# A change to a kernel

A Trainium2 kernel in raw Bass. Each change is traced through the code before it is run; then its result is given, and at the end why.

## The inputs

From the reference program:

~~~python
kernel_name = 'mk_seq_preln_d2_jaxref_r8_a4e663'
~~~

The reference program's inputs, by name, type and shape:

~~~text
L0_attn_x: float32 [4, 512, 512]
L0_attn_attn_qkvw: float32 [512, 1536]
L0_attn_attn_qkvb: float32 [1536]
L0_attn_attn_ow: float32 [512, 512]
L0_attn_attn_ob: float32 [512]
L0_ffn_q_scales: float32 [512, 16]
L0_ffn_q_vals: int32 [512, 16, 32]
L0_ffn_bias: float32 [512]
L1_attn_wq: float32 [512, 512]
L1_attn_wk: float32 [512, 512]
L1_attn_wv: float32 [512, 512]
L1_attn_wo: float32 [512, 512]
L1_ffn_k0: bool [512, 512]
L1_ffn_s0: float32 []
L1_ffn_k1: bool [512, 512]
L1_ffn_s1: float32 []
L1_ffn_k2: bool [512, 512]
L1_ffn_s2: float32 []
~~~

## The kernel

This version passes the check below. Parts that the changes do not touch are left out, as marked.

~~~python
from contextlib import ExitStack
import numpy as np
import concourse.bass as bass
from concourse import mybir
B, T, C = 4, 512, 512
HEADS = 32
HD = C // HEADS
P = 128
KT = C // P
QT = T // P
TILES = B * QT
GROUPS = B * KT
GH = P // HD
QH = 4
PARTS = 3
NEG = -1e30
SCALE = HD ** -0.5
EPS = 1e-5
EXC = round(C * 0.8)
INH = 0.8 / (1.0 - 0.8)
Q_BLOCKS = (0, 1, 2, 0, 1, 0)
K_BLOCKS = (0, 0, 0, 1, 1, 2)
QK_ROWS = HD * len(Q_BLOCKS)
MAX_ROWS = QK_ROWS + PARTS
ALU = mybir.AluOpType
ACT = mybir.ActivationFunctionType
# ... lines 27 to 31 left out
AX_X = mybir.AxisListType.X
IDENT, MASK_S, MASK_ST = 0, P, 2 * P
COS, SIN, NSIN = 3 * P, 3 * P + QT, 3 * P + 2 * QT
SGN_MUL, SGN_ADD = 3 * P + 3 * QT, 3 * P + 3 * QT + KT
CONSTS = 3 * P + 3 * QT + 2 * KT
def table_of_constants():
# ... lines 38 to 48 left out
    c[:, SGN_ADD:SGN_ADD + KT] = -w
    return c
def wait(eng, sem, value):
    if not (isinstance(value, int) and value <= 0):
        eng.wait_ge(sem, value)
def gated_wait(dve, gate, sem, value):
    dve.wait_ge(sem, value)
    dve.memset(gate[:, :], 0.0)
class Memory:
    def __init__(self, nc, ctx, tag):
        self.nc, self.ctx, self.tag, self.sems = nc, ctx, tag, []
    def sb(self, name, shape, dt=F32):
        return self.ctx.enter_context(self.nc.sbuf_tensor(f"{self.tag}_{name}", shape, dt))
    def bank(self, name):
        return self.ctx.enter_context(self.nc.psum_tensor(f"{self.tag}_{name}", [P, 512], F32))
    def sem(self, name):
        s = self.ctx.enter_context(self.nc.semaphore(f"{self.tag}_{name}"))
        self.sems.append(s)
        return s
    def clear_sems(self):
        with self.nc.Block() as block:
            @block.sync
            def _(sp):
                for s in self.sems:
                    sp.sem_clear(s)
def three_pass(pe, out, lhs_hi, lhs_lo, rhs_hi, rhs_lo, first, last):
    pe.matmul(out, lhs_hi, rhs_hi, start=first, stop=False)
    pe.matmul(out, lhs_hi, rhs_lo, start=False, stop=False)
    return pe.matmul(out, lhs_lo, rhs_hi, start=False, stop=last)
def over_batches(eng, tile):
    for qt in range(QT):
        tile(0, qt, True, True)
    with eng.Fori(1, B - 1) as b:
        for qt in range(QT):
            tile(b, qt, True, True)
    for qt in range(QT):
        tile(B - 1, qt, qt < QT - 1, qt < QT - 2)
def pre_phase(nc, layer, io, X, V, parts_dram, const):
    rope = layer == 1
    W3 = 3 * C
    with ExitStack() as ctx:
        m = Memory(nc, ctx, f"pre{layer}")
        w_raw = m.sb("w_raw", [P, 2, W3])
        w_hi = m.sb("w_hi", [P, KT, W3], F32R)
        w_lo = m.sb("w_lo", [P, KT, W3], F32R)
        bias = None if rope else m.sb("bias", [P, W3])
        eps = m.sb("eps", [P, 1])
        gate = m.sb("gate", [P, 1])
# ... lines 97 to 106 left out
        parts = m.sb("parts", [P, 2, 2, PARTS, KT, 2 * P], BF16)
        xT_bank = m.bank("xT")
        out_bank = [m.bank(n) for n in ("q", "k", "v")]
        qkT_bank = [m.bank("qT"), m.bank("kT")]
        w_in = [m.sem(f"w_in{i}") for i in range(2)]
        bias_in, x_in = m.sem("bias_in"), m.sem("x_in")
# ... lines 113 to 125 left out
        def xtile(j):
            return X[:, bass.ds(j * C, C)]
        def vslice(b, kt):
            return V[:, bass.ds(b * (QT * C), QT * C)].rearrange("p (g k c) -> p g k c", g=KT, k=QT)[:, :, kt, :]
        with nc.Block() as block:
            @block.sync
            def _(sp):
                if layer == 0:
                    sp.dma_start(X[:, 0:QT * C].rearrange("p (t c) -> p t c", t=QT), x_dram[0]).then_inc(x_in, 16)
                for k in range(KT):
                    if k >= 2:
                        sp.wait_ge(w_lo_done, k - 1)
                    if rope:
                        for n, name in enumerate(("L1_attn_wq", "L1_attn_wk", "L1_attn_wv")):
                            sp.dma_start(w_raw[:, k % 2, n * C:(n + 1) * C], io[name][k * P:(k + 1) * P, :])\
                              .then_inc(w_in[k % 2], 16)
                    else:
                        sp.dma_start(w_raw[:, k % 2, :], io["L0_attn_attn_qkvw"][k * P:(k + 1) * P, :])\
                          .then_inc(w_in[k % 2], 16)
                if not rope:
                    sp.dma_start(bias[:, :], io["L0_attn_attn_qkvb"].to_broadcast([P, W3])).then_inc(bias_in, 16)
                    for b in range(1, B):
                        sp.wait_ge(x_in, 16 * b)
                        sp.dma_start(X[:, b * QT * C:(b + 1) * QT * C].rearrange("p (t c) -> p t c", t=QT),
                                     x_dram[b]).then_inc(x_in, 16)
                with sp.Fori(0, B) as b:
                    for pair in range(2):
                        for n in range(2):
                            sp.wait_ge(l_done[n], 4 * b + 2 * pair + 2)
                            for part in range(PARTS):
                                dst = parts_dram[bass.ds(4 * b, KT), n, part, :, pair * 256:pair * 256 + 256]
                                sp.dma_start(dst.rearrange("g p t -> p g t"), parts[:, pair, n, part, :, :])\
                                  .then_inc(parts_out[pair], 16)
                for pair in range(2):
                    sp.wait_ge(parts_out[pair], B * 96)
            @block.scalar
            def _(act):
                def ln_std(j, par):
                    act.wait_ge(ln_step, 3 * j + 2)
                    act.activation(std[:, par, :], mean_var[:, par, 1:2], ACT.Sqrt, bias=eps[:, 0:1])\
                       .then_inc(std_done, 1)
                def x_high(j, par):
                    act.wait_ge(xT_done, j + 1)
                    act.activation(xT_hi[:, par, :], xT_bank[:, :], ACT.Copy).then_inc(xh_done, 1)
                def tile(b, kt, xt, ln):
                    j = 4 * b + kt
                    if xt:
                        x_high(j + 1, (kt + 1) % 2)
                    if rope:
                        for n in range(2):
                            act.wait_ge(mm_done[n], j + 1)
                            act.activation(turned[:, n, :], out_bank[n][:, :], ACT.Copy,
                                           scale=const[:, COS + kt:COS + kt + 1]).then_inc(turn_done[n], 1)
                    if ln:
                        ln_std(j + 2, kt % 2)
                    if rope:
                        act.wait_ge(mm_done[2], j + 1)
                        act.activation(vslice(b, kt), out_bank[2][:, :].rearrange("p (g c) -> p g c", g=KT), ACT.Copy)\
                           .then_inc(ev_done[2], 1)
                    pair, at = kt // 2, kt % 2 * P
                    for n in range(2):
                        act.wait_ge(qkT_done[n], j + 1)
                        if kt % 2 == 0:
                            wait(act, parts_out[pair], 96 * b)
                        act.activation(parts[:, pair, n, 0, :, at:at + P],
                                       qkT_bank[n][:, :].rearrange("p (g t) -> p g t", g=KT), ACT.Copy)\
                           .then_inc(h_done[n], 1)
                        act.wait_ge(r_done[n], j + 1)
                        act.activation(parts[:, pair, n, 1, :, at:at + P],
                                       rest[:, n, :].rearrange("p (g t) -> p g t", g=KT), ACT.Copy)\
                           .then_inc(m_done[n], 1)
                act.wait_ge(eps_set, 1)
                ln_std(0, 0)
                ln_std(1, 1)
                for k in range(KT):
                    act.wait_ge(w_in[k % 2], (48 if rope else 16) * (k // 2 + 1))
                    act.activation(w_hi[:, k, :], w_raw[:, k % 2, :], ACT.Copy).then_inc(w_hi_done, 1)
                x_high(0, 0)
                over_batches(act, tile)
            @block.vector
            def _(dve):
                dve.memset(eps[:, :], EPS).then_inc(eps_set, 1)
                def ln(j, par, batch):
                    if layer == 0:
                        gated_wait(dve, gate, x_in, 16 * (batch + 1))
                    dve.bn_stats(stats[:, par, :], xtile(j)).then_inc(ln_step, 1)
# ... lines 212 to 215 left out
                    dve.wait_ge(ln_step, 3 * j + 3)
                    wait(dve, xT_done, j - 1)
                    dve.tensor_scalar(xn[:, par, :], xtile(j), mean_var[:, par, 0:1], rstd[:, par, 0:1],
                                      ALU.subtract, ALU.mult).then_inc(xn_done, 1)
                def x_low(j, par):
                    dve.wait_ge(xh_done, j + 1)
                    dve.tensor_tensor(xT_lo[:, par, :], xT_bank[:, :], xT_hi[:, par, :], ALU.subtract)\
                       .then_inc(xl_done, 1)
                def evacuate(b, kt, n):
# ... lines 225 to 231 left out
                    elif not rope:
                        dve.tensor_tensor(qk[:, n, par, :], out_bank[n][:, :], bias[:, n * C:(n + 1) * C], ALU.add)\
                           .then_inc(ev_done[n], 1)
                    else:
                        dve.wait_ge(turn_done[n], j + 1)
                        x = out_bank[n][:, :].rearrange("p (i e) -> p e i", e=2)
# ... lines 238 to 276 left out
            def _(pe):
                ident = const[:, IDENT:IDENT + P]
                def x_transpose(j, par):
                    pe.wait_ge(xn_done, j + 1)
                    wait(pe, xl_done, j)
                    for k in range(KT):
                        t = pe.transpose(xT_bank[:, k * P:(k + 1) * P], xn[:, par, k * P:(k + 1) * P], ident)
                    t.then_inc(xT_done, 1)
                def project(j, par, n):
                    wait(pe, ev_done[n], j)
                    for k in range(KT):
                        mm = three_pass(pe, out_bank[n][:, :], xT_hi[:, par, k * P:(k + 1) * P],
                                        xT_lo[:, par, k * P:(k + 1) * P], w_hi[:, k, n * C:(n + 1) * C],
                                        w_lo[:, k, n * C:(n + 1) * C], k == 0, k == KT - 1)
                    mm.then_inc(mm_done[n], 1)
                def qk_transpose(j, par, n):
                    pe.wait_ge(ev_done[n], j + 1)
                    wait(pe, r_done[n], j)
                    for g in range(KT):
                        t = pe.transpose(qkT_bank[n][:, g * P:(g + 1) * P], qk[:, n, par, g * P:(g + 1) * P], ident)
                    t.then_inc(qkT_done[n], 1)
                def tile(b, kt, next_x, _):
                    j, par = 4 * b + kt, kt % 2
                    if next_x:
                        x_transpose(j + 1, 1 - par)
                    pe.wait_ge(xl_done, j + 1)
                    project(j, par, 0)
                    project(j, par, 1)
                    qk_transpose(j, par, 0)
                    project(j, par, 2)
                    qk_transpose(j, par, 1)
                x_transpose(0, 0)
                pe.wait_ge(w_lo_done, KT)
                over_batches(pe, tile)
        m.clear_sems()
def attention_phase(nc, layer, heads, parts_dram, const):
    causal = layer == 1
    STEPS = 2 * QT
    SPAN = 1 if causal else 2
    with ExitStack() as stack:
        m = Memory(nc, stack, f"att{layer}")
        q_rows = m.sb("q_rows", [P, 4, QH, T], BF16)
        k_rows = m.sb("k_rows", [P, 4, QH, T], BF16)
        v_group = m.sb("v_group", [P, 2, QT, GH, 2 * HD])
        probs = m.sb("probs", [P, 2, QH, T])
        row_max = m.sb("row_max", [P, 2, QT, QH])
        max_rest = m.sb("max_rest", [P, QT, QH])
        zeros = m.sb("zeros", [P, QT, QH])
        max_parts = m.sb("max_parts", [P, QT, PARTS, QH], BF16)
        max_rows = m.sb("max_rows", [PARTS * QH, 2, T], BF16)
        sums = m.sb("sums", [P, QT, QH])
        o_rows = m.sb("o_rows", [P, T])
        identb = m.sb("identb", [P, P], BF16)
        maskb = m.sb("maskb", [P, 2, P], BF16)
        s_banks = stack.enter_context(nc.psum_tensor(f"att{layer}_s", [P, QT, 512], F32))
        st_bank = [m.bank(f"st{i}") for i in range(2)]
        o_bank = m.bank("o")
        t_bank = m.bank("t")
        t_half = t_bank[:, :].bitcast(BF16)
        consts_set, ones_set = m.sem("consts_set"), m.sem("ones_set")
        qk_in = [m.sem(f"qk_in{i}") for i in range(4)]
        s_tile, s_max = m.sem("s_tile"), m.sem("s_max")
        part_step, parts_ready, maxT_done = m.sem("part_step"), m.sem("parts_ready"), m.sem("maxT_done")
        max_copied = m.sem("max_copied")
        max_in = [m.sem(f"max_in{i}") for i in range(2)]
        st_tile, exp_done, pv_done = m.sem("st_tile"), m.sem("exp_done"), m.sem("pv_done")
        v_ready, o_copied, oT_done = m.sem("v_ready"), m.sem("o_copied"), m.sem("oT_done")
        sums_done, ctx_done = m.sem("sums_done"), m.sem("ctx_done")
        QK_DMAS = 2 * len(Q_BLOCKS)
        def loads(t, par):
            return 8 * QK_DMAS * (t - par) + 16 * QK_DMAS
        with nc.Block() as block:
            def over_groups(eng, group, head, tail):
                for t in range(head):
                    group(t, t % 2)
                pairs = (GROUPS - head - tail) // 2
                with eng.Fori(0, pairs) as i:
                    group(2 * i + head, head % 2)
                    group(2 * i + head + 1, (head + 1) % 2)
                for t in range(head + 2 * pairs, GROUPS):
                    group(t, t % 2)
            @block.sync
            def _(sp):
                def load(t, par, quad):
                    buf = 2 * par + quad
                    for rows, n, blocks in ((q_rows, 0, Q_BLOCKS), (k_rows, 1, K_BLOCKS)):
                        for i, part in enumerate(blocks):
                            src = parts_dram[bass.ds(t, 1), n, part, quad * 64:quad * 64 + 64, :]
                            sp.dma_start(rows[i * HD:(i + 1) * HD, buf, :, :],
                                         src.rearrange("o (h d) t -> d (o h) t", d=HD)).then_inc(qk_in[buf], 16)
                def place_max(v, par, quad):
                    sp.wait_ge(max_copied, v + 1)
                    for part in range(PARTS):
                        sp.dma_start(q_rows[QK_ROWS + part:QK_ROWS + part + 1, 2 * par + quad, :, :],
                                     max_rows[part * QH:(part + 1) * QH, quad, :]).then_inc(max_in[quad], 16)
                def group(t, par):
                    static = isinstance(t, int)
                    place_max(2 * t + 1, par, 1)
                    if not static or t + 2 < GROUPS:
                        sp.wait_ge(st_tile, 16 * (2 * t + 1))
                        load(t + 2, par, 0)
                    if not static or t + 1 < GROUPS:
                        place_max(2 * t + 2, 1 - par, 0)
                    if not static or t + 2 < GROUPS:
                        sp.wait_ge(st_tile, 16 * (2 * t + 2))
                        load(t + 2, par, 1)
                for t in range(2):
                    for quad in range(2):
                        load(t, t, quad)
                place_max(0, 0, 0)
                over_groups(sp, group, 1, 3)
            @block.gpsimd
            def _(pool):
                for par in range(2):
                    pool.memset(v_group[:, par, :, :, :], 1.0).then_inc(ones_set, 1)
                for buf in range(4):
                    pool.wait_ge(ones_set, 2 + buf)
                    pool.memset(k_rows[QK_ROWS:MAX_ROWS, buf, :, :], -1.0).then_inc(ones_set, 1)
                pool.wait_ge(ones_set, 6)
                pool.memset(zeros[:, :, :], 0.0).then_inc(ones_set, 1)
                pool.wait_ge(ones_set, 7)
                def max_split(v, quad):
                    pool.wait_ge(s_max, 16 * (v + 1))
                    wait(pool, maxT_done, v)
                    pool.tensor_tensor(max_parts[:, :, 0, :], row_max[:, quad, :, :], zeros[:, :, :], ALU.add)\
                        .then_inc(part_step, 1)
                    pool.wait_ge(part_step, 3 * v + 1)
                    pool.tensor_tensor(max_rest[:, :, :], row_max[:, quad, :, :], max_parts[:, :, 0, :], ALU.subtract)\
                        .then_inc(part_step, 1)
                    pool.wait_ge(part_step, 3 * v + 2)
                    pool.tensor_tensor(max_parts[:, :, 1, :], max_rest[:, :, :], zeros[:, :, :], ALU.add)\
                        .then_inc(part_step, 1)
                    pool.wait_ge(part_step, 3 * v + 3)
                    pool.tensor_tensor(max_parts[:, :, 2, :], max_rest[:, :, :], max_parts[:, :, 1, :], ALU.subtract)\
                        .then_inc(parts_ready, 1)
                def group(t, par):
                    wait(pool, pv_done, STEPS * (t - 1))
                    src = heads[:, bass.ds(t * C, C)].rearrange("p (k h d) -> p k h d", k=QT, h=GH)
                    for k in range(QT):
                        copy = pool.tensor_copy(v_group[:, par, k, :, 0:HD], src[:, k, :, :])
                    copy.then_inc(v_ready, 1)
                    if not isinstance(t, int) or t + 1 < GROUPS:
                        max_split(2 * t + 2, 0)
                        max_split(2 * t + 3, 1)
                max_split(0, 0)
                max_split(1, 1)
                over_groups(pool, group, 3, 1)
            @block.vector
            def _(dve):
                dve.tensor_copy(identb[:, :], const[:, IDENT:IDENT + P]).then_inc(consts_set, 1)
                dve.tensor_copy(maskb[:, :, :], const[:, MASK_S:MASK_S + 2 * P].rearrange("p (a c) -> p a c", a=2))\
                   .then_inc(consts_set, 1)
                def head_max(v, quad, h):
                    for qt in range(0, QT, SPAN):
                        n = (qt + 1) * P if causal else T
                        dve.wait_ge(s_tile, 16 * v + 4 * h + qt + SPAN)
                        dve.reduce_max(row_max[:, quad, qt:qt + SPAN, h:h + 1], s_banks[:, qt:qt + SPAN, 0:n], AX_X)\
                           .then_inc(s_max, SPAN)
                def normalize(v, t, quad):
                    dve.wait_ge(oT_done, v + 1)
                    o = t_bank[:, :].rearrange("p (q h d) -> p q h d", q=QT, h=QH)
                    dve.reciprocal(sums[:, :, :], o[:, :, :, HD]).then_inc(sums_done, 1)
                    dve.wait_ge(sums_done, v + 1)
                    dst = heads[:, bass.ds(t * C, C)].rearrange("p (q c) -> p q c", q=QT)
                    dst = dst[:, :, quad * 64:quad * 64 + 64].rearrange("p q (h d) -> p q h d", h=QH)
                    inv = sums[:, :, :].unsqueeze(3).to_broadcast([P, QT, QH, HD])
                    dve.tensor_tensor(dst, o[:, :, :, 0:HD], inv, ALU.mult).then_inc(ctx_done, 1)
                def group(t, par):
                    static = isinstance(t, int)
                    for s in range(STEPS):
                        if not static or t + 1 < GROUPS:
                            head_max(2 * t + 2 + s // QH, s // QH, s % QH)
                        if s == 2 and not (static and t == 0):
                            normalize(2 * t - 1, t - 1, 1)
                        if s == 6:
                            normalize(2 * t, t, 0)
                for s in range(STEPS):
                    head_max(s // QH, s // QH, s % QH)
                over_groups(dve, group, 1, 1)
                normalize(2 * GROUPS - 1, GROUPS - 1, 1)
            @block.scalar
            def _(act):
                def copy_max(v, quad):
                    act.wait_ge(maxT_done, v + 1)
                    act.activation(max_rows[:, quad, :], t_half[0:PARTS * QH, 0:T], ACT.Copy).then_inc(max_copied, 1)
                def copy_out(v, step):
                    act.wait_ge(pv_done, step + 1)
                    act.activation(o_rows[:, :], o_bank[:, :], ACT.Copy).then_inc(o_copied, 1)
                def group(t, par):
                    first = isinstance(t, int) and t == 0
                    last = isinstance(t, int) and t + 1 == GROUPS
                    for s in range(STEPS):
                        k = s % QT
                        q0 = k * P if causal else 0
                        for h in range(QH):
                            act.wait_ge(st_tile, 4 * STEPS * t + 4 * s + h + 1)
                            act.activation(probs[:, s % 2, h, q0:T], st_bank[h % 2][:, q0:T], ACT.Exp, scale=SCALE)\
                               .then_inc(exp_done, 1)
                            if s == 1 and h == 0 and not first:
                                copy_out(2 * t - 1, STEPS * t - 1)
                            if s == 2 and h == 0:
                                copy_max(2 * t + 1, 1)
                            if s == 5 and h == 0:
                                copy_out(2 * t, STEPS * t + 3)
                            if s == 6 and h == 0 and not last:
                                copy_max(2 * t + 2, 0)
                copy_max(0, 0)
                over_groups(act, group, 1, 1)
                copy_out(2 * GROUPS - 1, STEPS * GROUPS - 1)
            @block.tensor
            def _(pe):
                pe.wait_ge(consts_set, 2)
                pe.wait_ge(ones_set, 6)
                def score_tile(v, buf, h, qt):
                    n = (qt + 1) * P if causal else T
                    wait(pe, s_max, 16 * v + 4 * h + qt - qt % SPAN + SPAN - QT)
                    mm = pe.matmul(s_banks[:, qt, 0:n], q_rows[0:QK_ROWS, buf, h, qt * P:(qt + 1) * P],
                                   k_rows[0:QK_ROWS, buf, h, 0:n], start=True, stop=not causal)
                    if causal:
                        mm = pe.matmul(s_banks[:, qt, n - P:n], identb[:, :], maskb[:, 0, :], start=False, stop=True)
                    mm.then_inc(s_tile, 1)
                def shifted_tile(t, s, buf, h):
                    k = s % QT
                    q0 = k * P if causal else 0
                    wait(pe, exp_done, 4 * STEPS * t + 4 * s + h - 1)
                    mm = pe.matmul(st_bank[h % 2][:, q0:T], k_rows[0:MAX_ROWS, buf, h, k * P:(k + 1) * P],
                                   q_rows[0:MAX_ROWS, buf, h, q0:T], start=True, stop=not causal)
                    if causal:
                        mm = pe.matmul(st_bank[h % 2][:, q0:q0 + P], identb[:, :], maskb[:, 1, :], start=False, stop=True)
                    mm.then_inc(st_tile, 1)
                def weigh(t, par, s):
                    k = s % QT
                    q0 = k * P if causal else 0
                    step = STEPS * t + s
                    if k == 0:
                        wait(pe, o_copied, 2 * t + s // QT)
                        pe.wait_ge(v_ready, t + 1)
                    pe.wait_ge(exp_done, 4 * step + 4)
                    for h in range(QH):
                        mm = pe.matmul(o_bank[32 * h:32 * h + 32, q0:T], v_group[:, par, k, s // QT * QH + h, :],
                                       probs[:, s % 2, h, q0:T], start=(k == 0), stop=(k == QT - 1))
                    mm.then_inc(pv_done, 1)
                def max_transpose(v):
                    pe.wait_ge(parts_ready, v + 1)
                    wait(pe, max_copied, v)
                    wait(pe, ctx_done, v - 2)
                    for qt in range(QT):
                        t = pe.transpose(t_half[0:PARTS * QH, qt * P:(qt + 1) * P],
                                         max_parts[:, qt, :, :], identb[:, :])
                    t.then_inc(maxT_done, 1)
                def out_transpose(v, maxima):
                    pe.wait_ge(o_copied, v + 1)
                    pe.wait_ge(max_copied, maxima)
                    wait(pe, ctx_done, v)
                    for qt in range(QT):
                        t = pe.transpose(t_bank[:, qt * P:(qt + 1) * P], o_rows[:, qt * P:(qt + 1) * P],
                                         const[:, IDENT:IDENT + P])
                    t.then_inc(oT_done, 1)
                def group(t, par):
                    first = isinstance(t, int) and t == 0
                    last = isinstance(t, int) and t + 1 == GROUPS
                    for s in range(STEPS):
                        quad = s // QT
                        if s % QT == 0:
                            if not last:
                                pe.wait_ge(qk_in[2 * (1 - par) + quad], loads(t + 1, 1 - par))
                            pe.wait_ge(max_in[quad], 16 * PARTS * (t + 1))
                        shifted_tile(t, s, 2 * par + quad, 0)
                        shifted_tile(t, s, 2 * par + quad, 1)
                        if not last:
                            for r in range(QT):
                                score_tile(2 * t + 2 + quad, 2 * (1 - par) + quad, s % QT, r)
                        shifted_tile(t, s, 2 * par + quad, 2)
                        shifted_tile(t, s, 2 * par + quad, 3)
                        if s > 0:
                            weigh(t, par, s - 1)
                        elif not first:
                            weigh(t - 1, 1 - par, STEPS - 1)
                        if s == 1:
                            max_transpose(2 * t + 1)
                        if s == 2 and not first:
                            out_transpose(2 * t - 1, 2 * t + 2)
                        if s == 5 and not last:
                            max_transpose(2 * t + 2)
                        if s == 6:
                            out_transpose(2 * t, 2 * t + 2 if last else 2 * t + 3)
                for quad in range(2):
                    pe.wait_ge(qk_in[quad], loads(0, 0))
                    for h in range(QH):
                        for qt in range(QT):
                            score_tile(quad, quad, h, qt)
                max_transpose(0)
                over_groups(pe, group, 1, 1)
                weigh(GROUPS - 1, 1, STEPS - 1)
                out_transpose(2 * GROUPS - 1, 2 * GROUPS)
        m.clear_sems()
def fetch_outputs(sp, heads, a_tile, b, qt, a_in, aT_done):
    j = QT * b + qt
    wait(sp, aT_done, j - 1)
    src = heads[:, bass.ds(b * (QT * C), QT * C)].rearrange("p (g q c) -> p g q c", g=KT, q=QT)[:, :, qt, :]
    sp.dma_start(a_tile[:, qt % 2, :].rearrange("p (g c) -> p g c", g=KT), src).then_inc(a_in[qt % 2], 16)
def outputs_in(b, qt):
    return 16 * (b * (QT // 2) + qt // 2 + 1)
def low_part(dve, out, bank, high):
    return dve.tensor_tensor(out, bank, high, ALU.subtract)
def post0_phase(nc, io, X, heads, const):
    with ExitStack() as stack:
        m = Memory(nc, stack, "post0")
        wo_raw = m.sb("wo_raw", [P, KT, C])
        codes = m.sb("codes", [P, KT, C], I32)
        scales = m.sb("scales", [P, KT, C])
        wf_raw = m.sb("wf_raw", [P, KT, C])
        w_hi = m.sb("w_hi", [P, 2, KT, C], F32R)
        w_lo = m.sb("w_lo", [P, 2, KT, C], F32R)
        bias = m.sb("bias", [P, 2, C])
        eps = m.sb("eps", [P, 1])
        gate = m.sb("gate", [P, 1])
        a_tile = m.sb("a_tile", [P, 2, C])
        aT_hi = m.sb("aT_hi", [P, 2, C], F32R)
        aT_lo = m.sb("aT_lo", [P, 2, C], F32R)
        xT_hi = m.sb("xT_hi", [P, 2, C], F32R)
        xT_lo = m.sb("xT_lo", [P, 2, C], F32R)
        xn = m.sb("xn", [P, 2, C])
        stats = m.sb("stats", [P, 6])
        mean_var = m.sb("mean_var", [P, 2])
        std = m.sb("std", [P, 1])
        rstd = m.sb("rstd", [P, 1])
        aT_bank, xT_bank = m.bank("aT"), m.bank("xT")
        o_bank = [m.bank(f"o{i}") for i in range(2)]
        f_bank = [m.bank(f"f{i}") for i in range(2)]
        w_in = [m.sem(f"w_in{i}") for i in range(2)]
        bias_in, eps_set, dequant = m.sem("bias_in"), m.sem("eps_set"), m.sem("dequant")
        w_hi_done, w_lo_done = m.sem("w_hi_done"), m.sem("w_lo_done")
        a_in = [m.sem(f"a_in{i}") for i in range(2)]
        aT_done, ah_done, al_done = m.sem("aT_done"), m.sem("ah_done"), m.sem("al_done")
        xT_done, xh_done, xl_done = m.sem("xT_done"), m.sem("xh_done"), m.sem("xl_done")
        o_done, f_done = m.sem("o_done"), m.sem("f_done")
        add_step, ln_step, std_done, xn_done = m.sem("add_step"), m.sem("ln_step"), m.sem("std_done"), m.sem("xn_done")
        o_read, f_read, x_final = m.sem("o_read"), m.sem("f_read"), m.sem("x_final")
        def xtile(j):
            return X[:, bass.ds(j * C, C)]
        with nc.Block() as block:
            @block.sync
            def _(sp):
                fetch_outputs(sp, heads, a_tile, 0, 0, a_in, aT_done)
                fetch_outputs(sp, heads, a_tile, 0, 1, a_in, aT_done)
                sp.dma_start(wo_raw[:, :, :], io["L0_attn_attn_ow"].rearrange("(k p) n -> p k n", p=P)).then_inc(w_in[0], 16)
                sp.dma_start(codes[:, :, :], io["L0_ffn_q_vals"].rearrange("(k p) n -> p k n", p=P)).then_inc(w_in[1], 16)
                for k in range(KT):
                    for s in range(4):
                        sp.dma_start(scales[32 * s:32 * s + 32, k, :],
                                     io["L0_ffn_q_scales"][4 * k + s:4 * k + s + 1, :].to_broadcast([32, C]))\
                          .then_inc(w_in[1], 16)
                sp.dma_start(bias[:, 0, :], io["L0_attn_attn_ob"].to_broadcast([P, C])).then_inc(bias_in, 16)
                sp.dma_start(bias[:, 1, :], io["L0_ffn_bias"].to_broadcast([P, C])).then_inc(bias_in, 16)
                def tile(b, qt, one, two):
                    if two:
                        fetch_outputs(sp, heads, a_tile, b + (qt + 2) // QT, (qt + 2) % QT, a_in, aT_done)
                over_batches(sp, tile)
            @block.scalar
            def _(act):
                def high(out, bank, ready, j, done):
                    act.wait_ge(ready, j + 1)
                    act.activation(out, bank, ACT.Copy).then_inc(done, 1)
                def ln_std(j):
                    act.wait_ge(ln_step, 3 * j + 2)
                    act.activation(std[:, :], mean_var[:, 1:2], ACT.Sqrt, bias=eps[:, 0:1]).then_inc(std_done, 1)
                def tile(b, qt, one, two):
                    j, par = QT * b + qt, qt % 2
                    high(xT_hi[:, par, :], xT_bank[:, :], xT_done, j, xh_done)
                    if two:
                        high(aT_hi[:, par, :], aT_bank[:, :], aT_done, j + 2, ah_done)
                    if one:
                        ln_std(j + 1)
                act.wait_ge(w_in[0], 16)
                act.activation(w_hi[:, 0, :, :], wo_raw[:, :, :], ACT.Copy).then_inc(w_hi_done, 1)
                act.wait_ge(eps_set, 1)
                high(aT_hi[:, 0, :], aT_bank[:, :], aT_done, 0, ah_done)
                high(aT_hi[:, 1, :], aT_bank[:, :], aT_done, 1, ah_done)
                act.wait_ge(dequant, 2)
                act.activation(w_hi[:, 1, :, :], wf_raw[:, :, :], ACT.Copy).then_inc(w_hi_done, 1)
                ln_std(0)
                over_batches(act, tile)
            @block.vector
            def _(dve):
                dve.memset(eps[:, :], EPS).then_inc(eps_set, 1)
                def low(out, bank, hi, ready, j, done):
                    dve.wait_ge(ready, j + 1)
                    low_part(dve, out, bank, hi).then_inc(done, 1)
                def attended(j, par):
                    dve.wait_ge(o_done, j + 1)
# ... lines 668 to 676 left out
                    dve.wait_ge(ln_step, 3 * j + 3)
                    wait(dve, xT_done, j - 1)
                    dve.tensor_scalar(xn[:, par, :], xtile(j), mean_var[:, 0:1], rstd[:, 0:1],
                                      ALU.subtract, ALU.mult).then_inc(xn_done, 1)
                def final(j, par):
                    dve.wait_ge(f_done, j + 1)
                    dve.tensor_tensor(xtile(j), f_bank[par][:, :], xtile(j), ALU.add).then_inc(f_read, 1)
                    dve.wait_ge(f_read, j + 1)
                    dve.tensor_tensor(xtile(j), xtile(j), bias[:, 1, :], ALU.add).then_inc(x_final, 1)
                def tile(b, qt, one, two):
                    j, par = QT * b + qt, qt % 2
                    low(xT_lo[:, par, :], xT_bank[:, :], xT_hi[:, par, :], xh_done, j, xl_done)
                    if one:
                        attended(j + 1, 1 - par)
                    if two:
                        low(aT_lo[:, par, :], aT_bank[:, :], aT_hi[:, par, :], ah_done, j + 2, al_done)
                    final(j, par)
# ... lines 694 to 707 left out
            def _(pe):
                ident = const[:, IDENT:IDENT + P]
                def a_transpose(b, qt):
                    wait(pe, al_done, QT * b + qt)
                    pe.wait_ge(a_in[qt % 2], outputs_in(b, qt))
                    for g in range(KT):
                        t = pe.transpose(aT_bank[:, g * P:(g + 1) * P], a_tile[:, qt % 2, g * P:(g + 1) * P], ident)
                    t.then_inc(aT_done, 1)
                def product(bank, hi, lo, w, done):
                    for k in range(KT):
                        mm = three_pass(pe, bank[:, :], hi[:, k * P:(k + 1) * P], lo[:, k * P:(k + 1) * P],
                                        w_hi[:, w, k, :], w_lo[:, w, k, :], k == 0, k == KT - 1)
                    mm.then_inc(done, 1)
                def attended(j, par):
                    pe.wait_ge(al_done, j + 1)
                    wait(pe, o_read, j - 1)
                    product(o_bank[par], aT_hi[:, par, :], aT_lo[:, par, :], 0, o_done)
                def tile(b, qt, one, two):
                    j, par = QT * b + qt, qt % 2
                    pe.wait_ge(xn_done, j + 1)
                    wait(pe, xl_done, j)
                    for k in range(KT):
                        t = pe.transpose(xT_bank[:, k * P:(k + 1) * P], xn[:, par, k * P:(k + 1) * P], ident)
                    t.then_inc(xT_done, 1)
                    if one:
                        attended(j + 1, 1 - par)
                    if two:
                        a_transpose(b + (qt + 2) // QT, (qt + 2) % QT)
                    pe.wait_ge(xl_done, j + 1)
                    wait(pe, f_read, j - 1)
                    product(f_bank[par], xT_hi[:, par, :], xT_lo[:, par, :], 1, f_done)
                a_transpose(0, 0)
                pe.wait_ge(w_lo_done, 1)
                attended(0, 0)
                a_transpose(0, 1)
                pe.wait_ge(w_lo_done, 2)
                over_batches(pe, tile)
        m.clear_sems()
def post1_phase(nc, io, X, heads, const, out):
    with ExitStack() as stack:
        m = Memory(nc, stack, "post1")
        wo_raw = m.sb("wo_raw", [P, KT, C])
        bits = m.sb("bits", [P, 3, KT, C], U8)
# ... lines 751 to 767 left out
        rstd = m.sb("rstd", [P, 1])
        aT_bank = m.bank("aT")
        xT_bank = [m.bank(f"xT{i}") for i in range(2)]
        o_bank = [m.bank(f"o{i}") for i in range(2)]
        h_bank = [m.bank(f"h{i}") for i in range(2)]
        w_in = [m.sem(f"w_in{i}") for i in range(3)]
        eps_set, s_ready, signs_done = m.sem("eps_set"), m.sem("s_ready"), m.sem("signs_done")
# ... lines 775 to 782 left out
        BANKS = 3 * QT
        def xtile(j):
            return X[:, bass.ds(j * C, C)]
        with nc.Block() as block:
            def over(eng, batch):
                batch(0, True)
                with eng.Fori(1, B - 1) as b:
                    batch(b, True)
                batch(B - 1, False)
            @block.sync
            def _(sp):
                fetch_outputs(sp, heads, a_tile, 0, 0, a_in, aT_done)
                fetch_outputs(sp, heads, a_tile, 0, 1, a_in, aT_done)
                sp.dma_start(wo_raw[:, :, :], io["L1_attn_wo"].rearrange("(k p) n -> p k n", p=P)).then_inc(w_in[0], 16)
                for n in range(3):
                    sp.dma_start(bits[:, n, :, :], io[f"L1_ffn_k{n}"].rearrange("(k p) n -> p k n", p=P))\
                      .then_inc(w_in[1], 16)
                    sp.dma_start(s_in[:, n:n + 1], io[f"L1_ffn_s{n}"].to_broadcast([P, 1])).then_inc(w_in[2], 16)
                for qt in range(2, QT):
                    fetch_outputs(sp, heads, a_tile, 0, qt, a_in, aT_done)
                def batch(b, more):
                    if more:
                        for qt in range(QT):
                            fetch_outputs(sp, heads, a_tile, b + 1, qt, a_in, aT_done)
                    sp.wait_ge(x_final, QT * b + QT)
                    sp.dma_start(out[bass.ds(b, 1)].rearrange("o (t p) c -> p (o t) c", p=P),
                                 X[:, bass.ds(b * (QT * C), QT * C)].rearrange("p (t c) -> p t c", t=QT))\
                      .then_inc(x_out, 16)
                over(sp, batch)
                sp.wait_ge(x_out, 16 * B)
            @block.scalar
            def _(act):
                def a_high(j, par):
                    act.wait_ge(aT_done, j + 1)
                    act.activation(aT_hi[:, par, :], aT_bank[:, :], ACT.Copy).then_inc(ah_done, 1)
                def ln_std(j):
                    act.wait_ge(ln_step, 3 * j + 2)
                    act.activation(std[:, :], mean_var[:, 1:2], ACT.Sqrt, bias=eps[:, 0:1]).then_inc(std_done, 1)
                def layer_high(b, n):
                    for k in range(KT):
                        act.wait_ge(h_done, BANKS * b + KT * n + k + 1)
                        act.activation(act_hi[:, n + 1, k, :], h_bank[k % 2][:, :], ACT.Relu, scale=s2x[:, n:n + 1])\
                           .then_inc(hh_done, 1)
                def turn_high(b):
                    for qt in range(QT):
                        act.wait_ge(xT_done, QT * b + qt + 1)
                        act.activation(act_hi[:, 0, :, qt * P:(qt + 1) * P],
                                       xT_bank[qt % 2][:, :].rearrange("p (k t) -> p k t", k=KT), ACT.Copy)\
                           .then_inc(xh_done, 1)
                def batch(b, more):
                    j = QT * (b + 1)
                    turn_high(b)
                    if more:
                        a_high(j, 0)
                    layer_high(b, 0)
                    if more:
                        ln_std(j)
                        a_high(j + 1, 1)
                    layer_high(b, 1)
                    if more:
                        ln_std(j + 1)
                        a_high(j + 2, 0)
                        a_high(j + 3, 1)
                        ln_std(j + 2)
                        ln_std(j + 3)
                act.wait_ge(w_in[0], 16)
                act.activation(wo_hi[:, :, :], wo_raw[:, :, :], ACT.Copy).then_inc(w_hi_done, 1)
                act.wait_ge(eps_set, 1)
                act.wait_ge(s_ready, 1)
                a_high(0, 0)
                for j in range(QT):
                    if j + 1 < QT:
                        a_high(j + 1, (j + 1) % 2)
                    ln_std(j)
                over(act, batch)
            @block.vector
            def _(dve):
# ... lines 860 to 862 left out
                def a_low(j, par):
                    dve.wait_ge(ah_done, j + 1)
                    low_part(dve, aT_lo[:, par, :], aT_bank[:, :], aT_hi[:, par, :]).then_inc(al_done, 1)
# ... lines 866 to 915 left out
                for j in range(QT):
# ... lines 917 to 919 left out
                    if j < 3:
                        for k in range(KT):
                            mul = const[:, SGN_MUL + k:SGN_MUL + k + 1] if j else 2.0
                            add = const[:, SGN_ADD + k:SGN_ADD + k + 1] if j else -1.0
                            dve.tensor_scalar(signs[:, j, k, :], bits[:, j, k, :], mul, add, ALU.mult, ALU.add)\
                               .then_inc(signs_done, 1)
                over(dve, batch)
            @block.tensor
            def _(pe):
                ident = const[:, IDENT:IDENT + P]
                def a_transpose(b, qt):
                    wait(pe, al_done, QT * b + qt)
                    pe.wait_ge(a_in[qt % 2], outputs_in(b, qt))
                    for g in range(KT):
                        t = pe.transpose(aT_bank[:, g * P:(g + 1) * P], a_tile[:, qt % 2, g * P:(g + 1) * P], ident)
                    t.then_inc(aT_done, 1)
                def attended(j, par):
                    pe.wait_ge(al_done, j + 1)
                    wait(pe, o_read, j - 1)
                    for k in range(KT):
                        mm = three_pass(pe, o_bank[par][:, :], aT_hi[:, par, k * P:(k + 1) * P],
                                        aT_lo[:, par, k * P:(k + 1) * P], wo_hi[:, k, :], wo_lo[:, k, :],
                                        k == 0, k == KT - 1)
                    mm.then_inc(o_done, 1)
                def bank_free(b, use):
                    if use < 2:
                        wait(pe, x_final, QT * b - 1 + use)
                    elif use < 2 * KT + 2:
                        pe.wait_ge(hl_done, 2 * KT * b + use - 1)
                    else:
                        pe.wait_ge(x_final, QT * b + use - 2 * KT - 1)
                def layer(b, n):
                    for o in range(KT):
                        bank_free(b, KT * n + o)
                        for k in range(KT):
                            if n:
                                pe.wait_ge(hl_done, 2 * KT * b + KT * (n - 1) + k + 1)
                            w = signs[:, n, k, o * P:(o + 1) * P]
                            pe.matmul(h_bank[o % 2][:, :], w, act_hi[:, n, k, :], start=(k == 0), stop=False)
                            mm = pe.matmul(h_bank[o % 2][:, :], w, act_lo[:, n, k, :], start=False, stop=(k == KT - 1))
                        mm.then_inc(h_done, 1)
                def last_layer(b):
                    for qt in range(QT):
                        bank_free(b, 2 * KT + qt)
                        for k in range(KT):
                            pe.wait_ge(hl_done, 2 * KT * b + KT + k + 1)
                            w = signs[:, 2, k, :]
                            pe.matmul(h_bank[qt % 2][:, :], act_hi[:, 2, k, qt * P:(qt + 1) * P], w,
                                      start=(k == 0), stop=False)
                            mm = pe.matmul(h_bank[qt % 2][:, :], act_lo[:, 2, k, qt * P:(qt + 1) * P], w,
                                           start=False, stop=(k == KT - 1))
                        mm.then_inc(h_done, 1)
                def turn(b):
                    for qt in range(QT):
                        pe.wait_ge(xn_done, QT * b + qt + 1)
                        wait(pe, xl_done, QT * b + qt - 1)
                        for k in range(KT):
                            t = pe.transpose(xT_bank[qt % 2][:, k * P:(k + 1) * P], xn[:, qt, k * P:(k + 1) * P], ident)
                        t.then_inc(xT_done, 1)
                def batch(b, more):
# ... lines 980 to 983 left out
                    pe.wait_ge(xl_done, QT * b + QT)
                    layer(b, 0)
                    if more:
                        attended(j, 0)
                        a_transpose(b + 1, 1)
                    layer(b, 1)
                    if more:
                        attended(j + 1, 1)
# ... lines 992 to 1005 left out
def build(nc, io, out, phases=6):
    parts_dram = [nc.dram_tensor(f"qk_parts{i}", [GROUPS, 2, PARTS, P, T], BF16, kind="Internal").ap() for i in range(2)]
    with ExitStack() as ctx:
        m = Memory(nc, ctx, "main")
        X = m.sb("x", [P, TILES * C])
# ... lines 1011 to 1014 left out
            def _(sp):
                sp.dma_start(const[:, :], io["consts"]).then_inc(const_in, 16)
                sp.wait_ge(const_in, 16)
        heads = m.sb("heads", [P, TILES * C])
        for layer in range(2):
            if phases > 3 * layer:
                pre_phase(nc, layer, io, X, heads, parts_dram[layer], const)
            if phases > 3 * layer + 1:
                attention_phase(nc, layer, heads, parts_dram[layer], const)
            if layer == 0 and phases > 2:
                post0_phase(nc, io, X, heads, const)
            if layer == 1 and phases > 5:
                post1_phase(nc, io, X, heads, const, out)
TURNED = ("L0_ffn_q_scales", "L0_ffn_q_vals", "L1_attn_wq", "L1_attn_wk", "L1_attn_wv")
ROWS = ("L0_attn_attn_qkvb", "L0_attn_attn_ob", "L0_ffn_bias", "L1_ffn_s0", "L1_ffn_s1", "L1_ffn_s2")
def lay_out(inputs):
# ... lines 1031 to 1040 left out
    arrays["consts"] = table_of_constants()
    return arrays
def kernel(**inputs):
    import concourse.bacc as bacc
    from concourse.bass_utils import run_bass_kernel_spmd
    nc = bacc.Bacc("TRN2", target_bir_lowering=False, num_devices=1)
    arrays = lay_out(inputs)
    io = {name: nc.dram_tensor(f"in_{name}", a.shape, mybir.dt.from_np(a.dtype), kind="ExternalInput").ap()
          for name, a in arrays.items()}
    out = nc.dram_tensor("out", (B, T, C), F32, kind="ExternalOutput").ap()
    build(nc, io, out)
    r = run_bass_kernel_spmd(nc, [{f"in_{name}": a for name, a in arrays.items()}], core_ids=[0])
    return r.results[0]["out"]
~~~

## The check

Each version is built for the chip and then run in the instruction-level simulator with its race detector on. The run must end, and the outputs must be finite and agree with the reference within bounds. A version can fail by a data race, a semaphore race, a deadlock, NaN or inf, wrong values, a read of memory that it has not written, or a refusal by the build. The simulator fills memory that was never written with NaN and refuses most reads of bytes that still belong to an earlier tile. The race detector takes semaphore waits and drains, with what follows from them, as order. Queue order serves between TensorE's matmuls and transposes, except in the row-tile case below; on another engine it does not order a compute instruction's write after an earlier compute instruction's read, whatever the distance. It also counts as data races, when nothing orders them, two engines on one PSUM bank and 32-partition quadrant, reads included; two matmuls from different row tiles of one tiling mode into one bank and quadrant; and two Pool instructions in which different Q7 cores both read or both write the same 16 partitions, the cores being counted from each operand's start partition. A wait on an engine's compute instruction covers its earlier compute instructions. Most reads of SBUF or PSUM bytes last written under another tensor's name are refused, padding included.

## Change 1, to the kernel above

~~~diff
--- before.py
+++ after.py
@@ -328,8 +328,14 @@
         o_rows = m.sb("o_rows", [P, T])
         identb = m.sb("identb", [P, P], BF16)
         maskb = m.sb("maskb", [P, 2, P], BF16)
-        s_banks = stack.enter_context(nc.psum_tensor(f"att{layer}_s", [P, QT, 512], F32))
-        st_bank = [m.bank(f"st{i}") for i in range(2)]
+        if causal:
+            s_wide, s_narrow, s_both = m.bank("s_3"), m.bank("s_1"), m.bank("s_0_2")
+            s_bank = [s_both[:, 3 * P:], s_narrow[:, 0:2 * P], s_both[:, 0:3 * P], s_wide[:, :]]
+        else:
+            s_banks = stack.enter_context(nc.psum_tensor(f"att{layer}_s", [P, QT, 512], F32))
+            s_bank = [s_banks[:, qt, :] for qt in range(QT)]
+        ST_BANKS = 3 if causal else 2
+        st_bank = [m.bank(f"st{i}") for i in range(ST_BANKS)]
         o_bank = m.bank("o")
         t_bank = m.bank("t")
         t_half = t_bank[:, :].bitcast(BF16)
@@ -343,6 +349,10 @@
         v_ready, o_copied, oT_done = m.sem("v_ready"), m.sem("o_copied"), m.sem("oT_done")
         sums_done, ctx_done = m.sem("sums_done"), m.sem("ctx_done")
         QK_DMAS = 2 * len(Q_BLOCKS)
+        def st_use(s, h):
+            slot = 4 * (s % 2) + h
+            last = max(i for i in range(slot - 8, slot) if i % 8 % ST_BANKS == slot % ST_BANKS)
+            return st_bank[slot % ST_BANKS], slot - last
         def loads(t, par):
             return 8 * QK_DMAS * (t - par) + 16 * QK_DMAS
         with nc.Block() as block:
@@ -430,7 +440,8 @@
                     for qt in range(0, QT, SPAN):
                         n = (qt + 1) * P if causal else T
                         dve.wait_ge(s_tile, 16 * v + 4 * h + qt + SPAN)
-                        dve.reduce_max(row_max[:, quad, qt:qt + SPAN, h:h + 1], s_banks[:, qt:qt + SPAN, 0:n], AX_X)\
+                        src = s_bank[qt] if causal else s_banks[:, qt:qt + SPAN, 0:n]
+                        dve.reduce_max(row_max[:, quad, qt:qt + SPAN, h:h + 1], src, AX_X)\
                            .then_inc(s_max, SPAN)
                 def normalize(v, t, quad):
                     dve.wait_ge(oT_done, v + 1)
@@ -470,7 +481,7 @@
                         q0 = k * P if causal else 0
                         for h in range(QH):
                             act.wait_ge(st_tile, 4 * STEPS * t + 4 * s + h + 1)
-                            act.activation(probs[:, s % 2, h, q0:T], st_bank[h % 2][:, q0:T], ACT.Exp, scale=SCALE)\
+                            act.activation(probs[:, s % 2, h, q0:T], st_use(s, h)[0][:, q0:T], ACT.Exp, scale=SCALE)\
                                .then_inc(exp_done, 1)
                             if s == 1 and h == 0 and not first:
                                 copy_out(2 * t - 1, STEPS * t - 1)
@@ -490,19 +501,20 @@
                 def score_tile(v, buf, h, qt):
                     n = (qt + 1) * P if causal else T
                     wait(pe, s_max, 16 * v + 4 * h + qt - qt % SPAN + SPAN - QT)
-                    mm = pe.matmul(s_banks[:, qt, 0:n], q_rows[0:QK_ROWS, buf, h, qt * P:(qt + 1) * P],
+                    mm = pe.matmul(s_bank[qt], q_rows[0:QK_ROWS, buf, h, qt * P:(qt + 1) * P],
                                    k_rows[0:QK_ROWS, buf, h, 0:n], start=True, stop=not causal)
                     if causal:
-                        mm = pe.matmul(s_banks[:, qt, n - P:n], identb[:, :], maskb[:, 0, :], start=False, stop=True)
+                        mm = pe.matmul(s_bank[qt][:, n - P:n], identb[:, :], maskb[:, 0, :], start=False, stop=True)
                     mm.then_inc(s_tile, 1)
                 def shifted_tile(t, s, buf, h):
                     k = s % QT
                     q0 = k * P if causal else 0
-                    wait(pe, exp_done, 4 * STEPS * t + 4 * s + h - 1)
-                    mm = pe.matmul(st_bank[h % 2][:, q0:T], k_rows[0:MAX_ROWS, buf, h, k * P:(k + 1) * P],
+                    bank, back = st_use(s, h)
+                    wait(pe, exp_done, 4 * STEPS * t + 4 * s + h - back + 1)
+                    mm = pe.matmul(bank[:, q0:T], k_rows[0:MAX_ROWS, buf, h, k * P:(k + 1) * P],
                                    q_rows[0:MAX_ROWS, buf, h, q0:T], start=True, stop=not causal)
                     if causal:
-                        mm = pe.matmul(st_bank[h % 2][:, q0:q0 + P], identb[:, :], maskb[:, 1, :], start=False, stop=True)
+                        mm = pe.matmul(bank[:, q0:q0 + P], identb[:, :], maskb[:, 1, :], start=False, stop=True)
                     mm.then_inc(st_tile, 1)
                 def weigh(t, par, s):
                     k = s % QT
@@ -541,13 +553,13 @@
                             if not last:
                                 pe.wait_ge(qk_in[2 * (1 - par) + quad], loads(t + 1, 1 - par))
                             pe.wait_ge(max_in[quad], 16 * PARTS * (t + 1))
-                        shifted_tile(t, s, 2 * par + quad, 0)
-                        shifted_tile(t, s, 2 * par + quad, 1)
+                        for h in range(ST_BANKS):
+                            shifted_tile(t, s, 2 * par + quad, h)
                         if not last:
                             for r in range(QT):
                                 score_tile(2 * t + 2 + quad, 2 * (1 - par) + quad, s % QT, r)
-                        shifted_tile(t, s, 2 * par + quad, 2)
-                        shifted_tile(t, s, 2 * par + quad, 3)
+                        for h in range(ST_BANKS, QH):
+                            shifted_tile(t, s, 2 * par + quad, h)
                         if s > 0:
                             weigh(t, par, s - 1)
                         elif not first:
~~~

### Trace

1. Hunks in order.
 - Allocation: with `causal` (layer 1), the `[P, QT, 512]` tensor becomes banks s_3, s_1 and s_0_2, and `s_bank` maps qt to a slice. `ST_BANKS` is 3 when causal, else 2.
 - `st_use(s, h)`: gives the bank and the distance back to its previous use.
 - `head_max`: the `reduce_max` source becomes `s_bank[qt]` when causal.
 - ScalarE `group`: the Exp source is `st_use(s, h)[0]`.
 - `score_tile`: the destinations are `s_bank[qt]`. The `s_max` wait is unchanged.
 - `shifted_tile`: the bank comes from `st_use`, and the wait is `g - back + 1`, where g = 4*STEPS*t + 4s + h.
 - PE `group`: `ST_BANKS` shifted tiles precede the score tiles and the rest follow.

2. Bank count. Layer 0: 4 (`s_banks`) + 2 (st) + o + t = 8. Layer 1: 3 + 3 + 1 + 1 = 8. Eight banks per partition exist, so both fit. SBUF is untouched.

3. Slices of `s_bank` when causal. qt=0 is `s_both[:, 384:]`, 128 columns. qt=1 is `s_narrow[:, 0:256]`. qt=2 is `s_both[:, 0:384]`. qt=3 is 512 columns of `s_wide`. The right operand has n = 128, 256, 384, 512, so the widths match. The mask matmul's `[:, n - P:n]` gives slice columns 0:128, 128:256, 256:384 and 384:512, all in range. Bytes of qt=0 and qt=2 are disjoint, yet both lie in one 2 KiB bank.

4. Does sharing that bank damage accumulation? The qt=2 matmul with `start=True` clears written bits over the bank's quadrants, including qt=0's columns. The qt=0 group (score, then mask with `start=False`) was issued in full before qt=1 and qt=2, and PE matmuls complete in program order. The reverse holds for the next head: the qt=2 pair is complete before qt=0 starts again. Clearing touches bits and not data, so the values survive.

5. Does `st_use` pick correct distances? For layer 1 the slots 0..7 have banks 0,1,2,0,1,2,0,1.
 - Slot 0: candidates are -8..-1, the last on bank 0 is -2 (slot 6), back 2.
 - Slot 1: -1 (slot 7), back 2.
 - Slot 2: -3 (slot 5), back 5.
 - Slots 3 to 7: back 3.
 The 8-slot pattern spans two steps and STEPS is 8, so it stays aligned across groups. The previous use is tile g - back, whose Exp brings `exp_done` to g - back + 1, exactly the wait. At t=0, g=0 gives -1, g=1 gives 0 and g=2 gives -2, all skipped; g=3 gives 1, the Exp of g=0. For layer 0 back is always 2, giving the former g - 1. Reuse of the st banks is ordered.

6. Can three shifted tiles in front make a cycle? At even s, h=0 and h=1 need the Exps of the previous step's h=2 and h=3. h=2 at even s needs g-5, from the previous step. At odd s, h=0,1,2 need the previous step's h=1,2,3. h=3 needs the current h=0 at odd s, and at even s likewise g-3. Those Exps need `st_tile` increments already issued.
 The copies interleaved after h=0 are `copy_out(2t-1)`, which needs `weigh(t-1, ..., 7)` issued at s=0; `copy_max(2t+1)` at s=2, whose transpose is issued at s=1; `copy_out(2t)` at s=5, whose `pv_done` comes from s=4; and `copy_max(2t+2)` at s=6, whose transpose is issued at s=5. All producers stand earlier on PE, so there is no cycle here.

7. Is `probs[:, s % 2, h]` still protected against the weigh of step s-2? That weigh is issued at the end of step s-1, before every shifted tile of step s. The Exp waits on `st_tile` for its own tile, which covers earlier PE instructions. Loads by sync count `st_tile` totals of 16 per quad; the total per step remains 4, so those thresholds hold.

8. Now the s_0_2 bank between PE and VectorE. PE waits in `score_tile` with SPAN=1: 16v + 4h + qt - 3. For v=0, h=0: qt=0 waits -3, qt=1 waits -2, qt=2 waits -1, qt=3 waits 0, all skipped. So PE issues all four tiles with no wait on VectorE. VectorE for qt=0 executes `dve.wait_ge(s_tile, 1)` and then reads `s_both[:, 384:]`, partitions 0-127. PE writes `s_both[:, 0:384]` for qt=2, all partitions. What orders the read before this write? Such an order would need `s_max >= 1` on PE before qt=2, and the first wait reaching 1 is the one for h=1, qt=0 (0+4+0-3 = 1), which comes later. What would order the write before the read? That would need `s_tile >= 3`, but the read waits for 1. Neither line exists.

9. Middle trip, v=5, h=2. PE qt=2 waits 80 + 8 - 1 = 87, the reduction of the previous head's qt=2 (16v+4h-1). VectorE's qt=0 read of this head is increment 89. Unordered again. In the other direction, PE qt=0 of h=3 waits 80+12-3 = 89, while VectorE's qt=2 read of h=2 is increment 91 and may run beside that write. The last group has no score tiles but the loop has raced long before.

10. Do disjoint columns excuse it? The Trainium skill's PSUM page says that a TensorE write and a VectorE read in one bank and 32-partition quadrant collide even on disjoint columns, and that guards must go by bank and quadrant. The stated detector counts the same. In the kernel before the change, each qt had its own bank and its four-increment distance sufficed; with two qt values in one bank it does not. The initial loop issues `score_tile(quad, quad, h, qt)` directly with no other wait between qt values.

11. `reduce_max` now takes a 2-D `[P, n]` source with a `[P, 1, 1]` output, where the source was `[P, 1, n]`. The element count per partition is one either way. The Trainium skill does not say whether the builder compares ranks; no refusal is shown. Operands are PSUM read by VectorE, legal.

12. Weighing: layer 0 keeps its banks and waits. In layer 1, the first head's qt=0 reduction against the qt=2 score write into s_0_2 has no order on any schedule, and it repeats for every head. The rank question of step 11 is only a minor possibility. The forecast is a data race in the form of a PSUM bank conflict.

Verdict before the run: it fails with a data race (chance of passing: 4 in 100).

### Result

The version failed with a data race.

~~~text
PsumBankConflict: PSUM bank conflict (core 0): DVE READ(att1_s_0_2) and the earlier PE WRITE(att1_s_0_2) both use PSUM bank 2, partitions 0-31, and nothing orders them: the earlier instruction is PE instruction #3846 and engine DVE is only synchronized with PE instructions through #3842.
Prior Instruction I-8393 :  PE Matmult out=[dt.float32@att1_s_0_2_set+256:[[512, 128], [1, 128]]] in=[dt.bfloat16@att1_maskb_set:[[256, 128], [1, 128]], dt.bfloat16@att1_identb_set:[[128, 128], [1, 128]]] start_tensor_calc=False stop_tensor_calc=True tile_size=(128, 128) tile_position=(0, 0)  update:S[att1_s_tile]++1
Current Instruction I-7450 : DVE TensorReduce wait:S[att1_s_tile]>=1 out=[dt.float32@att1_row_max_set:[[32, 128], [1, 1]]] in=[dt.float32@att1_s_0_2_set+384:[[512, 128], [1, 128]]] op=AluOpType.max axis=AxisListType.X  update:S[att1_s_max]++1
~~~

## Trying a fix

Step 8 found it: DVE I-7450 waits `s_tile` >= 1, synchronized only through PE #3842, while I-8393, PE #3846, is qt=2's mask write into s_0_2. PE needs 16v+4h+1 before qt=2 and, by step 9, 16v+4h-1 before qt=0; the `s_max` wait in `score_tile` must supply both.

~~~diff
--- before.py
+++ after.py
@@ -501,5 +501,6 @@
                 def score_tile(v, buf, h, qt):
                     n = (qt + 1) * P if causal else T
-                    wait(pe, s_max, 16 * v + 4 * h + qt - qt % SPAN + SPAN - QT)
+                    freed = (-1, -2, 1, 0)[qt] if causal else qt - qt % SPAN + SPAN - QT
+                    wait(pe, s_max, 16 * v + 4 * h + freed)
                     mm = pe.matmul(s_bank[qt], q_rows[0:QK_ROWS, buf, h, qt * P:(qt + 1) * P],
                                    k_rows[0:QK_ROWS, buf, h, 0:n], start=True, stop=not causal)
~~~

Each write into s_0_2 now follows the last reduction of that bank; qt=1 and qt=3 keep their counts, and layer 0 its formula. The new risk is a cycle: qt=2 needs the same head's qt=0 reduction, but its tile and any `normalize` before it depend only on earlier PE work. The three-bank rotation was rechecked and its waits hold. A hidden later fault is the remaining doubt; passing is likely. Chance of passing: 92 in 100.

The patched version passed the check.

The run confirms that the two changed waits clear the conflict; it was in the simulator, not on a chip. The patch cures the fault: TensorE now waits on the actual last reader of s_0_2. It gives up overlap at both waits: qt=2's write can no longer run beside the same head's qt=0 reduction, nor qt=0's write beside the previous head's qt=2 reduction. For the first pair, a higher `s_tile` wait in `head_max` is another place; qt=0 would still need its new wait.

## Why change 1 failed

The deciding rule is one engine per PSUM bank and 32-partition quadrant at a time, reads included. It stands in the check and on the Trainium skill's PSUM page, which measures a TensorE write against a VectorE read at disjoint columns as a `PSUM_COLLISION` when the accesses overlap, so a chip is exposed too. Before the change, a bank for each qt protected these lines: the `s_max` wait then named that bank's last reader.

The trace in hindsight. The forecast of a data race was right, and steps 8 and 10 decided it. Step 11's doubt about the rank of the `reduce_max` source is settled: the instruction was built and reached the simulator, and the patched version keeps that source form. The opposite race of step 9, the next head's qt=0 write beside the qt=2 read, is not named by the message; the patched version closes it with the `s_max` wait of 16v + 4h - 1.

To carry over. When tiles that had a PSUM bank each are packed into one bank, recompute the waits per bank and quadrant, in both directions: each access must be ordered against every access by another engine to the same bank and quadrant, reads included, even at disjoint columns.
